# A change to a kernel

A Trainium2 kernel in Tile. Each change is traced through the code before it is run; then its result is given, and at the end why.

## The inputs

From the reference program:

~~~python
kernel_name = 'mk_xattn_seq_d4_seqx_r4_3a6ed1'
~~~

The reference program's inputs, by name, type and shape:

~~~text
x: float32 [4, 1024, 288]
ctx_1152: float32 [4, 64, 288]
mask_BxSxS2_ff0: float32 [4, 1024, 64]
L0_xattn_ln1_g: float32 [288]
L0_xattn_ln1_b: float32 [288]
L0_xattn_wq1: float32 [288, 288]
L0_xattn_bq1: float32 [288]
L0_xattn_wk1: float32 [288, 288]
L0_xattn_bk1: float32 [288]
L0_xattn_wv1: float32 [288, 288]
L0_xattn_bv1: float32 [288]
L0_xattn_wo1: float32 [288, 288]
L0_xattn_bo1: float32 [288]
L0_xattn_ln2_g: float32 [288]
L0_xattn_ln2_b: float32 [288]
L0_xattn_wq2: float32 [288, 288]
L0_xattn_bq2: float32 [288]
L0_xattn_wk2: float32 [288, 288]
L0_xattn_bk2: float32 [288]
L0_xattn_wv2: float32 [288, 288]
L0_xattn_bv2: float32 [288]
L0_xattn_wo2: float32 [288, 288]
L0_xattn_bo2: float32 [288]
L0_xattn_ln3_g: float32 [288]
L0_xattn_ln3_b: float32 [288]
L0_xattn_wfc1: float32 [1152, 288]
L0_xattn_bfc1: float32 [1152]
L0_xattn_wfc2: float32 [288, 1152]
L0_xattn_bfc2: float32 [288]
L1_xattn_Wq: float32 [288, 288]
L1_xattn_Wk: float32 [288, 288]
L1_xattn_Wv: float32 [288, 288]
L1_xattn_Wo: float32 [288, 288]
L1_xattn_Wk_vip: float32 [288, 288]
L1_xattn_Wv_vip: float32 [288, 288]
L1_xattn_Wo_vip: float32 [288, 288]
L2_xattn_ln1_g: float32 [288]
L2_xattn_ln1_b: float32 [288]
L2_xattn_Wq1: float32 [288, 288]
L2_xattn_Wk1: float32 [288, 288]
L2_xattn_Wv1: float32 [288, 288]
L2_xattn_Wo1: float32 [288, 288]
L2_xattn_bo1: float32 [288]
L2_xattn_ln2_g: float32 [288]
L2_xattn_ln2_b: float32 [288]
L2_xattn_Wq2: float32 [288, 288]
L2_xattn_Wk2: float32 [288, 288]
L2_xattn_Wv2: float32 [288, 288]
L2_xattn_Wo2: float32 [288, 288]
L2_xattn_bo2: float32 [288]
L2_xattn_ln3_g: float32 [288]
L2_xattn_ln3_b: float32 [288]
L2_xattn_Wff1: float32 [288, 2304]
L2_xattn_bff1: float32 [2304]
L2_xattn_Wff2: float32 [1152, 288]
L2_xattn_bff2: float32 [288]
L3_xattn_ln1_g: float32 [288]
L3_xattn_ln1_b: float32 [288]
L3_xattn_wq1: float32 [288, 288]
L3_xattn_bq1: float32 [288]
L3_xattn_wk1: float32 [288, 288]
L3_xattn_bk1: float32 [288]
L3_xattn_wv1: float32 [288, 288]
L3_xattn_bv1: float32 [288]
L3_xattn_wo1: float32 [288, 288]
L3_xattn_bo1: float32 [288]
L3_xattn_ln2_g: float32 [288]
L3_xattn_ln2_b: float32 [288]
L3_xattn_wq2: float32 [288, 288]
L3_xattn_bq2: float32 [288]
L3_xattn_wk2: float32 [288, 288]
L3_xattn_bk2: float32 [288]
L3_xattn_wv2: float32 [288, 288]
L3_xattn_bv2: float32 [288]
L3_xattn_wo2: float32 [288, 288]
L3_xattn_bo2: float32 [288]
L3_xattn_ln3_g: float32 [288]
L3_xattn_ln3_b: float32 [288]
L3_xattn_wfc1: float32 [1152, 288]
L3_xattn_bfc1: float32 [1152]
L3_xattn_wfc2: float32 [288, 1152]
L3_xattn_bfc2: float32 [288]
~~~

## The kernel

This version passes the check below. Parts that the changes do not touch are left out, as marked.

~~~python
import math
from contextlib import ExitStack, contextmanager
import concourse.bass as bass
import concourse.tile as tile
from concourse import mybir, bass_isa
from concourse.masks import make_identity
from concourse._compat import with_exitstack
F32 = mybir.dt.float32
BF16 = mybir.dt.bfloat16
I32 = mybir.dt.int32
AF = mybir.ActivationFunctionType
ALU = mybir.AluOpType
AX = mybir.AxisListType
PSUM = bass.MemoryType.PSUM
P = 128
B, S, C, H, D, T, FF = 4, 1024, 288, 16, 18, 64, 1152
NTB = S // P
NT = B * NTB
CK, NC3 = 96, 3
HP = 32
NG = 4
N_VIP = T - 4
MAGIC = 12582912.0
SCALE = 1.0 / math.sqrt(D)
N_TERMS = 6
EXP, GELU = "exp", "gelu"
CB = (C + N_TERMS) // NC3
class Net:
# ... lines 29 to 32 left out
        self.wk = None
# ... lines 34 to 49 left out
    def work(self, name, bufs=2):
        outer = self.wk
        with self.tc.tile_pool(name=name, bufs=bufs) as self.wk:
            yield
        self.wk = outer
    def ps2(self):
        return self.pa.tile([P, 2, 512], F32, tag="A", name="ps2")
    def ps1(self, dt=F32):
        return self.pb.tile([P, 512 if dt == F32 else 1024], dt, tag="B", name="ps1")
    def tmp(self, n, tag, dt=F32):
        return self.wk.tile([P, n], dt, tag=tag, name=tag)
# ... lines 61 to 72 left out
        st = self.stat([P, NTB, 6], "st")
# ... lines 74 to 81 left out
        nc.scalar.activation(y, y, AF.Exp, scale=-0.5)
# ... lines 83 to 115 left out
        kc = n // width
        am = self.stat([P, 1], "am")
        nc.vector.tensor_reduce(am, h, AX.X, ALU.max, apply_absolute_value=True)
        sc = self.stat([P, 1], "sc")
# ... lines 120 to 126 left out
        qT = self.wk.tile([width, kc, P], BF16, tag=f"qT{n}", name="qT")
# ... lines 128 to 143 left out
            "T": pool.tile([width, n_in // width, n_out + 1], BF16, name=f"{name}T"),
# ... lines 145 to 150 left out
    def quant_weight(self, pool, w, wd, bias, col0=0):
# ... lines 152 to 154 left out
        width, kc, _ = w["T"].shape
# ... lines 156 to 175 left out
            q = self.wk.tile([CK, n_in], BF16, tag=f"wq{n_in}", name="wq")
# ... lines 177 to 191 left out
        for vec, key in ((zw, "zw"), (nsw, "nsw")):
# ... lines 193 to 210 left out
        kc = lhs.shape[1]
# ... lines 212 to 228 left out
        ps = self.ps1()
# ... lines 230 to 233 left out
    def row_tile(self, ap, i):
        return ap[i * HP : (i + 1) * HP]
    def scores_qk(self, qT, kT, g, qt, i):
        ps = self.ps2()
# ... lines 238 to 248 left out
        for pr in range(2):
# ... lines 250 to 278 left out
        ps = self.ps1()
# ... lines 280 to 284 left out
    def pad_tile(self, pool, name, one=False):
# ... lines 286 to 301 left out
    def ctx_keys_T(self, kbd, pairs, bias=None):
# ... lines 303 to 331 left out
        ps = self.ps2()
# ... lines 333 to 374 left out
    def quant_self(self, L, w):
        tc, nc = self.tc, self.nc
        with tc.tile_pool(name=f"{L}aw", bufs=1) as wp, tc.tile_pool(name=f"{L}at", bufs=1) as at:
# ... lines 378 to 381 left out
            with tc.tile_pool(name=f"{L}an", bufs=2) as np_, self.work(f"{L}anw"):
# ... lines 383 to 385 left out
            with tc.tile_pool(name=f"{L}ep", bufs=3) as ep, self.work(f"{L}ak"):
# ... lines 387 to 394 left out
    def quant_ctx(self, L, w, ctxT, mask):
        tc, nc = self.tc, self.nc
        with ExitStack() as es:
            wp = es.enter_context(tc.tile_pool(name=f"{L}cw", bufs=1))
            ct = es.enter_context(tc.tile_pool(name=f"{L}ct", bufs=1))
# ... lines 400 to 408 left out
            kbd = ct.tile([P, B, NG, 4 * T], F32, name="kbd")
            vbd = ct.tile([P, B, 8, 2 * D], F32, name="vbd")
            nc.gpsimd.memset(vbd, 0.0)
            with tc.tile_pool(name=f"{L}cn", bufs=2) as np_, self.work(f"{L}cnw"):
# ... lines 413 to 470 left out
    def quant_ff(self, L, w, out):
        tc, nc = self.tc, self.nc
        x = self.x
        with ExitStack() as es:
# ... lines 475 to 479 left out
            with tc.tile_pool(name=f"{L}fn", bufs=1) as np_, self.work(f"{L}fnw"):
# ... lines 481 to 573 left out
    def vip_block(self, w, ctxT):
        tc, nc = self.tc, self.nc
        x = self.x
        with (
            tc.tile_pool(name="vw", bufs=1) as wp,
            tc.tile_pool(name="vt", bufs=2) as vt,
            self.work("vk"),
        ):
            wq = self.load_w(wp, w["Wq"], NG * P, "wq")
# ... lines 583 to 587 left out
            kbd = wp.tile([P, B, NG, 4 * T], F32, name="kbd")
            vbd = [wp.tile([P, B, 8, 2 * D], F32, name=f"vbd{n}") for n in range(2)]
            parts = (slice(0, N_VIP), slice(N_VIP, T))
            with tc.tile_pool(name="vn", bufs=1) as np_:
# ... lines 592 to 615 left out
            for b in range(B):
                for hf in range(2):
                    t0 = b * NTB + hf * 4
                    xT = vt.tile([CK, NC3, 512], F32, tag="xT", name="xT")
                    for j in range(4):
                        self.transpose_f32(xT[:, :, j * P : (j + 1) * P], x[:, t0 + j, :], CK, NC3)
                    qT = vt.tile([P, NG, 512], F32, tag="qT", name="qT")
# ... lines 623 to 692 left out
        nc.vector.tensor_reduce(nmn, src, AX.X, ALU.min, negate=True)
# ... lines 694 to 713 left out
        nc.scalar.activation(z, z, AF.Exp, scale=-1.0)
# ... lines 715 to 721 left out
        ps = self.ps1()
# ... lines 723 to 730 left out
    def fq_self_attn(self, w):
        tc, nc = self.tc, self.nc
        with ExitStack() as es:
# ... lines 734 to 741 left out
            with tc.tile_pool(name="f1w", bufs=1) as wp, tc.tile_pool(name="f1n", bufs=2) as np_:
# ... lines 743 to 763 left out
            sums = gp.tile([P, NT, H], F32, name="sums")
            at, ld, ep = pool("f1a", 1), pool("f1l", 2), pool("f1e", 3)
# ... lines 766 to 771 left out
                qT = at.tile([P, NG, S], F32, tag="qT", name="qT")
# ... lines 773 to 851 left out
    def fq_ctx_attn(self, w, ctxT):
        tc, nc = self.tc, self.nc
        with ExitStack() as es:
# ... lines 855 to 862 left out
            kbd = gp.tile([P, B, NG, 4 * T], F32, name="kbd")
# ... lines 864 to 866 left out
            with tc.tile_pool(name="f2n", bufs=1) as np_:
# ... lines 868 to 900 left out
            with tc.tile_pool(name="f2w", bufs=1) as wp:
                g2 = self.load_bc(wp, w["ln2_g"], C, "g2")
                b2 = self.load_bc(wp, w["ln2_b"], C, "b2")
                wq = self.load_w(wp, w["Wq2"], C, "wq")
# ... lines 905 to 919 left out
            sums = gp.tile([P, NT, H], F32, name="sums")
# ... lines 921 to 945 left out
            for t in range(NT):
# ... lines 947 to 952 left out
                nc.scalar.activation(e, ps, AF.Exp)
                pb = self.wk.tile([P, H, T], BF16, tag="exb", name="exb")
                nc.vector.tensor_scalar(pb, e, MAGIC, MAGIC, ALU.add, ALU.subtract)
                ssum = self.stat([P, H], "ssum")
                nc.vector.tensor_reduce(ssum, pb, AX.X, ALU.add)
                nc.vector.tensor_scalar(ssum, ssum, kq["zp"][:, 1:2], None, ALU.mult)
                eT = self.probs_T(pb.rearrange("p h k -> p (h k)"))
# ... lines 960 to 967 left out
    def fq_ff(self, w):
# ... lines 969 to 971 left out
        with (
            tc.tile_pool(name="f3w", bufs=1) as wp,
            tc.tile_pool(name="f3t", bufs=2) as ft,
            self.work("f3k"),
        ):
# ... lines 977 to 983 left out
            for b in range(B):
                stats = self.ln_stats(b, 1e-5)
                for hf in range(2):
                    hT = ft.tile([CK, NC3, 512], F32, tag="hT", name="hT")
                    for j in range(4):
                        h = self.ln_apply(b, hf * 4 + j, stats, g3, b3)
                        self.transpose_f32(hT[:, :, j * P : (j + 1) * P], h, CK, NC3)
                    u = ft.tile([P, nf, 512], F32, tag="u", name="u")
                    for f in range(nf):
# ... lines 993 to 1003 left out
                        nc.scalar.activation(
                            gl, ps[:, 0, :], AF.Gelu, bias=bf1[:, nf + f : nf + f + 1]
# ... lines 1006 to 1009 left out
                    for j in range(4):
                        t = b * NTB + hf * 4 + j
# ... lines 1012 to 1017 left out
        self.tc, self.nc, self.wk = net.tc, net.nc, None
        for k in ("cp", "sm", "idf", "idb", "ones", "x"):
            setattr(self, k, getattr(net, k))
class Fast(Net):
    R_MIN, R_MAX = 1e-30, 1e25
    def __init__(self, ctx, tc):
# ... lines 1024 to 1028 left out
        self.tiny = self.cp.tile([P, 1], F32, name="tiny")
        self.nc.vector.memset(self.tiny, 1e-8)
        self.nc.vector.memset(self.bad, 0.0)
    def verdict(self):
        nc = self.nc
        s = self.cp.tile([P, 1], F32, name="bads")
        nc.vector.tensor_reduce(s, self.bad, AX.X, ALU.max)
# ... lines 1036 to 1041 left out
    def psum8(self, name):
        with self.tc.tile_pool(name=f"{name}p", bufs=8, space=PSUM) as self.pb:
            yield
    def watch_range(self, lo, hi, t, name):
        nc = self.nc
        p = t.shape[0]
        ext = self.sm.tile([p, 2], F32, tag="ext", name=name)
        nc.vector.tensor_reduce(ext[:, 0:1], t, AX.X, ALU.max)
        nc.vector.tensor_reduce(ext[:, 1:2], t, AX.X, ALU.min)
        nc.vector.tensor_scalar(ext[:, 0:1], ext[:, 0:1], hi, None, ALU.is_gt)
        nc.vector.tensor_scalar(ext[:, 1:2], ext[:, 1:2], lo, None, ALU.is_lt)
        n = self.n_bad
        self.n_bad += 1
        nc.vector.tensor_tensor(self.bad[:p, n : n + 1], ext[:, 0:1], ext[:, 1:2], ALU.max)
    @staticmethod
    def weave(gens, width, every):
        gens, active, rounds = list(gens), [], 0
        while gens or active:
            if gens and len(active) < width and (rounds % every == 0 or not active):
                active.append(gens.pop(0))
            rounds += 1
            for g in list(active):
# ... lines 1064 to 1109 stand in the diff
        kc = (n + terms) // width
        if am is None:
# ... lines 1112 to 1118 stand in the diff
        for j in range(m):
            t = h[:, j, :]
            nc.vector.tensor_scalar(t, t, rs[:, j : j + 1], MAGIC, ALU.mult, ALU.add)
# ... lines 1122 to 1129 stand in the diff
        per, most = (2, kc) if kc == NC3 else (1, 5)
        for j0 in range(0, m, per):
            for c0 in range(0, kc, most):
                r = min(most, kc - c0)
                ps = self.ps1(BF16)
                for j in range(per):
                    for c in range(r):
                        k = j * r + c
                        nc.tensor.transpose(
                            ps[:width, k * P : (k + 1) * P],
                            q[:, j0 + j, (c0 + c) * width : (c0 + c + 1) * width],
                            self.idb,
                        )
                nc.scalar.copy(
                    qT[:, c0 : c0 + r, j0 * P : (j0 + per) * P].rearrange(
                        "p c (a t) -> p a c t", a=per
# ... lines 1146 to 1152 stand in the diff
    def norm_stats_of(self, t0, m, eps):
        nc = self.nc
        st = self.stat([P, NTB, 6], "st")[:, :m]
        mv = self.stat([P, NTB, 2], "mv")[:, :m]
        for j in range(m):
            nc.vector.bn_stats(st[:, j, :], self.x[:, t0 + j, :])
            nc.vector.bn_aggr(mv[:, j, :], st[:, j, :])
# ... lines 1160 to 1176 left out
    def norm_apply(self, h, t, stats, g, beta, t0=None):
        nc = self.nc
        rstd, nmr = stats
        j = t % NTB if t0 is None else t - t0
        nc.scalar.activation(
            h, self.x[:, t, :], AF.Identity, bias=nmr[:, j : j + 1], scale=rstd[:, j : j + 1]
# ... lines 1183 to 1185 left out
    def round_levels(self, h, tag):
        nc = self.nc
        _, m, n = h.shape
        sc = self.sm.tile([P, m], F32, tag=f"sc{tag}", name="sc", bufs=10)
        nc.vector.tensor_reduce(sc, h, AX.X, ALU.max, apply_absolute_value=True)
# ... lines 1191 to 1199 left out
    def turn_levels(self, q, width, qT):
        nc = self.nc
        _, m, n = q.shape
        kc = n // width
        ps = self.ps1(BF16)
        for j in range(m):
            for c in range(kc):
                k = j * kc + c
# ... lines 1208 to 1210 left out
        nc.scalar.copy(
            qT.rearrange("p c (a t) -> p a c t", a=m),
            ps[:width, : m * kc * P].rearrange("p (a c t) -> p a c t", a=m, c=kc),
        )
    def level_weight(self, pool, np_, parts, n_in, width, name, p=CK, spread=True):
        nc = self.nc
        n_out = sum(wd.shape[0] for wd, _ in parts)
        kc = n_in // width
        w = {"T": pool.tile([width, kc, n_out], BF16, name=f"{name}T")}
# ... lines 1220 to 1223 left out
        for wd, bias in parts:
            no = wd.shape[0]
            oc = no // p
            if spread:
                nc.gpsimd.dma_start(w["b"][:, col0 : col0 + no], bias.partition_broadcast(P))
# ... lines 1229 to 1232 left out
            nc.vector.tensor_reduce(mx, wn, AX.X, ALU.max)
            nc.vector.tensor_reduce(mn, wn, AX.X, ALU.min)
# ... lines 1235 to 1249 left out
            for c in range(oc):
# ... lines 1251 to 1253 left out
                q = self.wk.tile([p, n_in], BF16, tag=f"wq{n_in}", name="wq")
                nc.vector.tensor_scalar(q, t, hi[:, c : c + 1], None, ALU.min)
                for k0 in range(0, kc, 8):
                    m = min(8, kc - k0)
# ... lines 1258 to 1291 left out
    def level_pieces(self, np_, wd, n_in, width, p, put, sw, bias=None):
# ... lines 1293 to 1295 left out
        kc = (n_in + extra) // width
        per = max(1, 1152 // n_in)
# ... lines 1298 to 1303 left out
        for c0 in range(0, oc, per):
# ... lines 1305 to 1310 left out
            st = self.sm.tile([P, 6, 4], F32, tag="wps", name="wps", bufs=2)
# ... lines 1312 to 1332 left out
            for n in range(len(runs) + 1):
                now = ahead
# ... lines 1335 to 1375 left out
    def ctx_aside(self, w, ctxT, mask, cw, np_):
# ... lines 1377 to 1391 left out
        wq, wo = cw["wq"], cw["wo"]
# ... lines 1393 to 1475 left out
    def self_aside(self, w, sw, np_):
        nc = self.nc
        st = np_.tile([P, 2 * NG + 2 * NC3], F32, name="ssw")
        at = 0
# ... lines 1480 to 1495 left out
        ps = self.ps1()
# ... lines 1497 to 1504 left out
    def psum_attn(self, name):
        with (
            self.tc.tile_pool(name=f"{name}s", bufs=3, space=PSUM) as self.pa,
            self.tc.tile_pool(name=f"{name}b", bufs=2, space=PSUM) as self.pb,
        ):
            yield
    def quant_self(self, L, w, beside, ready):
        tc, nc = self.tc, self.nc
        with ExitStack() as es:
            pool = lambda name, bufs: es.enter_context(tc.tile_pool(name=name, bufs=bufs))
            wp, at = pool(f"{L}aw", 1), pool(f"{L}at", 2)
# ... lines 1516 to 1520 left out
                    m = {"T": wp.tile([CK, NC3, NG * P], BF16, name=f"w{k}1T")}
# ... lines 1522 to 1543 left out
            ep = pool(f"{L}ep", 6)
            es.enter_context(self.work(f"{L}ak"))
            ext = wp.tile([P, 2, 2 * B * NG], F32, name="sext")
# ... lines 1547 to 1574 left out
            def values(b):
                st = state[b]
# ... lines 1577 to 1593 left out
            def operands(b, g):
                st = state[b]
# ... lines 1596 to 1619 left out
            def output(b):
                a = state[b]["a"]
                now = None
                for j in range(0, NTB + 2, 2):
# ... lines 1624 to 1637 left out
                    now = ahead
# ... lines 1639 to 1661 left out
            state = {}
# ... lines 1663 to 1674 left out
            late, done = [], []
            def weigh(b, g, qh, kt, es_):
                st = state[b]
# ... lines 1678 to 1689 left out
                if done and kt == 1:
                    turn_heads()
                if kt == NTB - 1:
                    o = self.tmp(512, "oT")
                    nc.vector.tensor_copy(o, acc)
                    done.append((b, g, qh, o))
            def turn_heads():
                b, g, qh, o = done.pop()
                heads_done(b, g, qh, o)
                if (g, qh) == (NG - 1, 1):
                    side.append(output(b))
# ... lines 1701 to 1703 left out
            for b in range(B):
                state[b]["a"] = at.tile([P, NTB, C], F32, tag="a", name="a")
                for g in range(NG):
                    if g + 1 < NG:
                        side.insert(0, operands(b, g + 1))
                    elif b + 1 < B:
                        while side:
                            step()
                        side.append(operands(b + 1, 0))
                    if g == 1 and b + 1 < B:
                        side.append(levels(b + 1))
                        side.append(values(b + 1))
                    qT, kT = state[b]["qk", g]
                    for qh in range(2):
                        for kt in range(NTB):
                            pss = [self.ps2() for _ in range(2)]
                            for i in range(4):
                                nc.tensor.matmul(
                                    pss[i // 2][:, i % 2, :],
                                    lhsT=self.row_tile(kT, i)[:, kt * P : (kt + 1) * P],
                                    rhs=self.row_tile(qT, i)[:, qh * 512 : (qh + 1) * 512],
# ... lines 1725 to 1728 left out
                            for ps in pss:
                                e = ep.tile([P, 2, 512], F32, tag="e", name="e")
                                nc.scalar.activation(e, ps, AF.Exp, scale=SCALE)
                                es_.append(e)
                            late.append((b, g, qh, kt, es_))
                            if len(late) > 1:
                                weigh(*late.pop(0))
                            step()
            while late:
                weigh(*late.pop(0))
            turn_heads()
            run(spare)
            while side:
                step()
            self.watch_range(self.R_MIN, self.R_MAX, ext.rearrange("p a n -> p (a n)"), "wt")
    def stored_weight(self, pool, T_, sw, bias, name):
        nc = self.nc
        n = T_.shape[2]
        w = {"T": pool.tile(list(T_.shape), BF16, name=f"{name}T")}
        nc.sync.dma_start(w["T"], T_)
        for k, v in (("sw", sw), ("b", bias)):
            if v is None:
                continue
# ... lines 1752 to 1754 left out
    def quant_net(self, L, w, ctxT, mask, out, ready=None, vip=None):
        tc, nc = self.tc, self.nc
        with ExitStack() as es:
            pool = lambda name, bufs=1, **k: es.enter_context(
                tc.tile_pool(name=name, bufs=bufs, **k)
            )
            wp, dr = pool(f"{L}cv"), pool(f"{L}cd", space=bass.MemoryType.DRAM)
            cw = {
                "wq": {
                    "T": wp.tile([CK, NC3, NG * P], BF16, name="wq2T"),
# ... lines 1765 to 1769 left out
                "kbd": dr.tile([P, B, NG, 2 * T], F32, name="kbdd"),
# ... lines 1771 to 1781 left out
            self.quant_self(L, w, beside, ready)
# ... lines 1783 to 1791 left out
            first = next(ctx)
# ... lines 1793 to 1797 left out
            tops = fp.tile([P, NT], F32, name="tops")
            ctx_gens = [first] + [next(ctx) for _ in range(2 * B - 1)]
            cw["ext"] = rext
            ff_gens = self.ff_stage(g3, b3, w1, w2, tops, out, nb + 1)
            stages = [
                (ctx_gens, nb, lambda i, d: True, None),
                (ff_gens, nb + 1, lambda i, d: i // 2 in d[0], None),
            ]
            if vip:
# ... lines 1807 to 1816 stand in the diff
                es.enter_context(self.work(f"{L}rk"))
                parts = self.key_parts(vp)
                prep, vk = ExitStack(), []
                pk = prep.enter_context(tc.tile_pool(name="vn", bufs=1))
# ... lines 1821 to 1838 stand in the diff
            else:
                self.pb = pool(f"{L}p", 8, space=PSUM)
                es.enter_context(self.work(f"{L}rk"))
            self.run_stages(stages)
            for n, (t, what) in enumerate(
                ((rext, "wt"),) + (((ext, "vwx"),) if vip else ())
# ... lines 1845 to 1849 left out
    def ctx_stage(self, cw, g2, b2, pool, nb):
        nc = self.nc
        wq, wo, kb = cw["wq"], cw["wo"], cw["kb"]
        keys = {}
        def fetch(b):
            kbd = pool.tile([P, NG, 2 * T], F32, tag="kbd", name="kbd")
            vbd = pool.tile([P, 8, 2, HP], F32, tag="vbd", name="vbd")
            nc.sync.dma_start(kbd, cw["kbd"][:, b])
            nc.sync.dma_start(vbd, cw["vbd"][:, b])
            keys[b] = kbd, vbd
        def tokens(b, hf):
            t0 = b * NTB + hf * 4
            if hf == 0:
# ... lines 1863 to 1883 stand in the diff
                g = n
                if g < NG:
                    ps = self.ps1()
                    for k in range(NC3):
                        nc.tensor.matmul(
                            ps,
                            lhsT=wq["T"][:, k, g * P : (g + 1) * P],
                            rhs=hT[:, k, :],
                            start=(k == 0),
                            stop=(k == NC3 - 1),
# ... lines 1894 to 1903 stand in the diff
                        ps = self.ps1()
                        nc.tensor.matmul(
                            ps, lhsT=kbd[rows, g, :], rhs=qs[g][rows, :], start=True, stop=True
                        )
# ... lines 1908 to 1914 stand in the diff
                    for pr in range(2):
                        nc.tensor.matmul(
                            ps[pr * 64 : (pr + 1) * 64, :],
                            lhsT=vbd[:, 2 * g + pr].rearrange("p r d -> p (r d)"),
                            rhs=es_[g][:, pr, :],
                            start=True,
                            stop=True,
# ... lines 1922 to 1928 stand in the diff
                    for j in range(4):
                        cols = slice(j * P, (j + 1) * P)
                        nc.tensor.transpose(ps[:, cols], os_[g][:, cols], self.idf)
                    o = ps.rearrange("p (t i d) -> p t i d", t=4, i=4)
# ... lines 1933 to 1938 left out
                        ALU.mult,
                    )
                    m = (2 * b + hf) * NG + g
                    rf = r.rearrange("p t i o -> p (t i o)")
# ... lines 1943 to 1954 stand in the diff
    def ff_stage(self, g3, b3, w1, w2, tops, out, nb):
        nc = self.nc
        x = self.x
        stats = {}
# ... lines 1959 to 1974 stand in the diff
            for j in range(2):
                for n in range(3):
                    cols = slice(n * 384, (n + 1) * 384)
                    ps = self.ps1()
                    self.mm(ps[:, :384], hT[:, :, j * P : (j + 1) * P], w1["T"], n * 384, (n + 1) * 384)
                    nc.vector.tensor_tensor_reduce(
                        out=ff[:, j, cols],
                        in0=ps[:, :384],
                        in1=w1["sw"][:, cols],
                        scale=1.0,
                        scalar=-3e38,
                        op0=ALU.mult,
# ... lines 1987 to 2008 stand in the diff
        for j in range(sc.shape[1]):
            cols.append(self.tmp(P, "scol"))
            self.nc.vector.tensor_scalar(cols[j], self.ones, sc[:, j : j + 1], None, ALU.mult)
        return cols
    def over_tokens(self, sc, srep=None, cols=None):
        nc = self.nc
        m = sc.shape[1]
        ps = self.ps1()
# ... lines 2017 to 2021 left out
        if srep is None:
# ... lines 2023 to 2025 left out
    def pair_keys(self, kbd, pairs, bias=None):
        nc = self.nc
        for g in range(NG):
# ... lines 2029 to 2039 left out
            for i in range(4):
                rows = slice(i * HP, (i + 1) * HP)
                c0 = i % 2 * T
                dst = kbd[rows, :, g, c0 : c0 + T]
                src = ps[rows, : B * T].rearrange("p (b k) -> p b k", b=B)
                if bias is None:
                    nc.vector.tensor_copy(dst, src)
                else:
                    nc.vector.tensor_scalar(dst, src, bias[rows, g : g + 1], None, ALU.add)
    def prob_shift(self, gp, tp, top, sums, step):
# ... lines 2050 to 2053 left out
        r = tp.tile([P, NT * H], F32, name="rs")
# ... lines 2055 to 2062 left out
        parts = gp.tile([P, 3, NT * H], BF16, name="parts")
        for k in range(3):
            nc.vector.tensor_copy(parts[:, k, :], u)
            if k < 2:
                nc.vector.tensor_tensor(u, u, parts[:, k, :], ALU.subtract)
        return pd, parts
    def add_shift(self, qT, sp, parts, t):
        nc = self.nc
        for k in range(3):
            nc.gpsimd.tensor_copy(
                sp[:, :, D + k : D + k + 1], parts[:, k, t * H : (t + 1) * H].unsqueeze(2)
            )
        ps = self.ps1(BF16)
# ... lines 2076 to 2087 left out
        ps = self.ps1()
# ... lines 2089 to 2101 left out
    def product4(self, outs, lhs, rhs):
# ... lines 2103 to 2108 left out
        for i, o in enumerate(outs):
            nc.tensor.matmul(
                o,
                lhsT=self.row_tile(lhs(i), i)[:, 2, :],
                rhs=self.row_tile(rhs(i), i)[:, 2, :],
# ... lines 2114 to 2116 left out
    def key_parts(self, pool):
        nc = self.nc
        one = pool.tile([P, 4], F32, name="kp1")
# ... lines 2120 to 2133 left out
        sel = pool.tile([P, 2, P], F32, name="kps")
        nc.vector.memset(ind, 0.0)
        nc.vector.memset(flat, 0.0)
        for k in range(2):
# ... lines 2138 to 2143 left out
            nc.scalar.copy(sel[:, k, :], ps[:, :P])
        return ind.rearrange("p a k d s -> p a (k d s)"), sel
    def vip_aside(self, w, ctxT, vd, np_):
        nc = self.nc
        own = []
        for n, keys in enumerate((slice(0, N_VIP), slice(N_VIP, T))):
# ... lines 2150 to 2154 left out
            own.append(c)
# ... lines 2156 to 2160 left out
        def spread(dst, pairs):
# ... lines 2162 to 2172 left out
            for i in range(4):
                rows = slice(i * HP, (i + 1) * HP)
# ... lines 2175 to 2178 left out
        for g in range(NG):
            wk = [columns(n, g, f"wk{n}") for n in ("Wk", "Wk_vip")]
            wv = [columns(n, g, f"wv{n}") for n in ("Wvp", "Wv_vipp")]
            wos = []
            for n in ("Wop", "Wo_vipp"):
                wos.append(np_.tile([P, C], F32, tag=n, name=n))
                nc.sync.dma_start(wos[-1], w[n][g * P : (g + 1) * P, :])
# ... lines 2186 to 2199 stand in the diff
                for n in range(2):
                    for pr in range(2):
                        rows = slice(pr * 64, (pr + 1) * 64)
                        nc.tensor.matmul(
                            pss[pr][:, :C],
                            lhsT=ts[1 + n][rows, b, :],
                            rhs=wos[n][rows, :],
                            start=(n == 0),
                            stop=(n == 1),
                        )
# ... lines 2210 to 2251 stand in the diff
                    ps[c * 32 : (c + 1) * 32, :],
                    lhsT=ind[:, k, :],
                    rhs=e[:, 4 * k + c, :],
                    start=(k == 0),
                    stop=(k == 1),
# ... lines 2257 to 2281 stand in the diff
                    ps[:, :C],
                    lhsT=e[:, m, j * P : (j + 1) * P],
                    rhs=vo[:, m, :],
# ... lines 2285 to 2294 stand in the diff
        with ExitStack() as es:
            pool = lambda name, bufs, **k: es.enter_context(tc.tile_pool(name=name, bufs=bufs, **k))
            gp, dr = pool("f1g", 1), pool("f1d", 1, space=bass.MemoryType.DRAM)
            raw = [dr.tile([P, NTB, 3 * C], F32, name=f"raw{b}") for b in range(B)]
            rawq = [dr.tile([P, NTB, C], F32, name=f"rawq{b}") for b in range(B)]
            kept = {
                "kbd4": [P, B, NG, 4 * T], "kbd": [P, B, NG, 2 * T], "vbd": [P, B, 8, 2, HP]
            }
            keep = {k: dr.tile(n, BF16, name=f"d{k}") for k, n in kept.items()}
            mx = gp.tile([P, NT, 3], F32, name="mx")
            nmn = gp.tile([P, NT, 3], F32, name="nmn")
            qmx = gp.tile([P, NT, 1], F32, name="qmx")
            qmn = gp.tile([P, NT, 1], F32, name="qmn")
            kq = {}
            side = []
            def aside(n=1):
                while side and n:
                    if next(side[0], side) is side:
# ... lines 2313 to 2315 left out
            def context(np_):
                t = {k: np_.tile(n, BF16, name=k) for k, n in kept.items()}
                kbd4, kbd, vbd = (t[k] for k in kept)
# ... lines 2319 to 2363 left out
                for i in range(4):
                    rows = slice(i * HP, (i + 1) * HP)
# ... lines 2366 to 2368 left out
                    nc.gpsimd.tensor_copy(kbd[rows, :, :, c0 : c0 + T], src)
                    yield
                for b in range(B):
# ... lines 2372 to 2374 left out
                    for r in range(2):
                        rows = slice(r * T, (r + 1) * T)
# ... lines 2377 to 2383 left out
            with (
                self.psum("f1p"),
                tc.tile_pool(name="f1w", bufs=1) as wp,
                tc.tile_pool(name="f1n", bufs=2) as np_,
                self.work("f1k"),
            ):
# ... lines 2390 to 2393 left out
                side.append(context(wp))
# ... lines 2395 to 2419 left out
    def fq_passes(self, w, q, step, raw, rawq, qmx, qmn, side, aside):
        tc, nc = self.tc, self.nc
        with ExitStack() as es:
# ... lines 2423 to 2431 left out
            tp = tops.enter_context(tc.tile_pool(name="f1m", bufs=1))
            top = tp.tile([P, NT, H], F32, name="top")
            sums = tp.tile([P, NT, H], F32, name="sums")
            with (
                tc.tile_pool(name="f1l", bufs=3) as ld,
                tc.tile_pool(name="f1a", bufs=1) as at,
                tc.tile_pool(name="f1e", bufs=4) as ep,
                tc.tile_pool(name="f1x", bufs=3, space=PSUM) as self.pa,
                tc.tile_pool(name="f1y", bufs=2, space=PSUM) as self.pb,
            ):
# ... lines 2442 to 2473 left out
                for b in range(B):
                    ahead = levels(b + 1) if b + 1 < B else None
                    for g in range(NG):
                        for qt in range(NTB):
# ... lines 2478 to 2484 left out
                            for pr in range(2):
# ... lines 2486 to 2488 left out
                                for j, sc in enumerate(scs):
                                    nc.scalar.activation(
# ... lines 2491 to 2493 left out
                                        scale=rstep,
# ... lines 2495 to 2499 left out
            with tops:
                pd, parts = self.prob_shift(gp, tp, top, sums, step)
# ... lines 2502 to 2505 left out
            at, ot, ep = pool("f1o", 1), pool("f1q", 2), pool("f1p", 2)
# ... lines 2507 to 2592 left out
            late = []
# ... lines 2594 to 2610 left out
    def fq_tail(self, w, kq, keep, rawq, mx, nmn, beside):
        tc, nc = self.tc, self.nc
        with ExitStack() as es:
# ... lines 2614 to 2617 left out
            kt = {k: gp.tile(keep[k][1], BF16, name=k) for k in ("kbd", "vbd")}
            qb = [dr.tile([P, NG, S], BF16, name=f"qb{b}") for b in range(B)]
            with (
                self.psum8("f2"),
                tc.tile_pool(name="f2q", bufs=1) as qp,
                self.work("f2k0", 3),
            ):
# ... lines 2625 to 2628 left out
                sums = qp.tile([P, NT, H], F32, name="sums")
# ... lines 2630 to 2642 left out
                for t in range(NT):
# ... lines 2644 to 2659 left out
                    for m in range(2):
# ... lines 2661 to 2669 left out
                        nc.scalar.activation(
# ... lines 2671 to 2673 left out
                            scale=rstep,
# ... lines 2675 to 2681 left out
                pd, parts = self.prob_shift(gp, qp, top, sums, step)
# ... lines 2683 to 2700 left out
            def probs(t0):
                b, j0 = divmod(t0, NTB)
# ... lines 2703 to 2743 left out
            def forward(t0):
# ... lines 2745 to 2758 left out
                for f0 in range(0, nf, 2):
                    fs = range(f0, min(f0 + 2, nf))
                    cols = [c for f in fs for c in (nf + f, f)]
                    pss = [self.pf.tile([P, 512], F32, tag="F", name="psf") for _ in cols]
# ... lines 2763 to 2795 left out
            for t0 in range(0, NT, 4):
                gens = [probs(t0)] + ([forward(before), some(8)] if before is not None else [])
# ... lines 2798 to 2806 left out
    def scores_pair(self, qT, kT, g, qt, pr):
        pss = [self.ps2() for _ in range(2)]
# ... lines 2809 to 2819 left out
    def attend_levels(self, ep, qT, keys, v, b, qh, oT, step, late, aside):
# ... lines 2821 to 2837 left out
        for g in range(NG):
            kz = keys(g)
            for kt in range(NTB):
                pss = [self.ps2() for _ in range(2)]
# ... lines 2842 to 2857 left out
                if len(late) > 2:
                    st = late.pop(0)
# ... lines 2860 to 2862 left out
def tile_blocks(ctx: ExitStack, tc: tile.TileContext, a: dict, out: bass.AP):
# ... lines 2864 to 2873 left out
    with tc.tile_pool(name="L3sd", bufs=1, space=bass.MemoryType.DRAM) as dr:
        ready = {k: dr.tile([CK, NC3, NG * P], BF16, name=f"d{k}") for k in "qk"}
        ready |= {k: dr.tile([CK, NC3, C], BF16, name=f"d{k}") for k in "vo"}
        ready |= {f"s{k}": dr.tile([P, NG], F32, name=f"ds{k}") for k in "qk"}
        ready |= {f"s{k}": dr.tile([C], F32, name=f"ds{k}") for k in "vo"}
# ... lines 2879 to 2881 left out
    with tc.If(again > 0):
        gen = General(net)
# ... lines 2884 to 2948 left out
~~~

## The check

Each version is built for the chip and then run in the instruction-level simulator with its race detector on. The run must end, and the outputs must be finite and agree with the reference within bounds. A version can fail by a data race, a semaphore race, a deadlock, NaN or inf, wrong values, a read of memory that it has not written, or a refusal by the build. The simulator fills memory that was never written with NaN and refuses most reads of bytes that still belong to an earlier tile. Tile gives a tile its slot at its first write; tiles of one tag take their slots in the order in which the code first writes them, while other ready work may be reordered; a deadlock over slots is found when the kernel is built.

## Change 1, to the kernel above

~~~diff
--- before.py
+++ after.py
@@ -1064,46 +1064,48 @@
                 if next(g, gens) is gens:
                     active.remove(g)
     def run_stages(self, stages):
-        state = [{"gens": list(st[0]), "next": 0, "busy": 0, "done": set()} for st in stages]
-        active, mode, idle = [], None, 0
+        state = [{"next": 0, "busy": 0, "done": set()} for _ in stages]
+        active, mode, now = [], None, 0.0
         def begin():
             for st, sg in zip(state, stages):
                 while (
                     st["busy"] < sg[1]
-                    and st["next"] < len(st["gens"])
+                    and st["next"] < len(sg[0])
                     and sg[2](st["next"], [x["done"] for x in state])
                 ):
-                    active.append([st, sg, st["next"], st["gens"][st["next"]], None, 0])
+                    n = st["next"]
+                    active.append({"st": st, "sg": sg, "n": n, "at": now, "kind": None})
                     st["next"] += 1
                     st["busy"] += 1
+            active.sort(key=lambda a: stages.index(a["sg"]))
         begin()
         while active:
-            moved = False
-            for a in list(active):
-                st, sg, n, gen, want, _ = a
-                if want is not None and want != mode:
-                    a[5] += 1
-                    continue
-                moved = moved or want is not None
-                outer = self.pb, self.wk
-                if sg[3]:
-                    self.pb, self.wk = sg[3]()
-                said = next(gen, gen)
-                self.pb, self.wk = outer
-                a[4], a[5] = (None if said is gen else said), 0
-                if said is gen:
-                    active.remove(a)
-                    st["busy"] -= 1
-                    st["done"].add(n)
-            waits = [a for a in active if a[4] is not None and a[4] != mode]
-            if waits and (
-                mode is None
-                or len(waits) == len(active)
-                or max(a[5] for a in waits) > (2 if not moved else 6)
-            ):
-                mode = max(waits, key=lambda a: a[5])[4]
+            ready = [a for a in active if a["at"] <= now]
+            if not ready:
+                now = min(a["at"] for a in active)
+                continue
+            late = [a for a in ready if a["kind"] not in (None, mode)]
+            same = [a for a in ready if a["kind"] in (None, mode)]
+            if late and (not same or now - min(a["at"] for a in late) > 6.0):
+                a = min(late, key=lambda a: a["at"])
+                mode = a["kind"]
+            else:
+                a = same[0]
+            outer = self.pb, self.wk
+            if a["sg"][3]:
+                self.pb, self.wk = a["sg"][3]()
+            said = next(a["sg"][0][a["n"]], None)
+            self.pb, self.wk = outer
+            if said is None:
+                active.remove(a)
+                a["st"]["busy"] -= 1
+                a["st"]["done"].add(a["n"])
+            else:
+                now += said[0]
+                a["at"] = now + said[1]
+                a["kind"] = said[2] if len(said) > 2 else None
             begin()
-        assert all(len(st["done"]) == len(st["gens"]) for st in state)
+        assert all(len(st["done"]) == len(sg[0]) for st, sg in zip(state, stages))
     def levels(self, h, am, width, tag, terms=0, bufs=2):
         nc = self.nc
         _, m, n = h.shape
@@ -1112,7 +1114,7 @@
             am = self.stat([P, m], f"am{tag}")
             nc.vector.tensor_reduce(am, h, AX.X, ALU.max, apply_absolute_value=True)
         sc = self.sm.tile([P, m], F32, tag=f"sc{tag}", name="sc", bufs=6)
-        nc.scalar.activation(sc, am, AF.Identity, bias=self.tiny, scale=1.0 / 127.0)
+        nc.vector.tensor_scalar(sc, am, 1.0 / 127.0, 1e-8, ALU.mult, ALU.add)
         rs = self.stat([P, m], f"rs{tag}")
         nc.vector.reciprocal(rs, sc)
         q = self.wk.tile([P, m, n + terms], BF16, tag=f"q{tag}", name="q", bufs=bufs)
@@ -1122,8 +1124,7 @@
             nc.scalar.activation(q[:, j, :n], t, AF.Identity, bias=self.nmagic)
         if terms:
             self.three_parts(rs, [q[:, :, n + a : n + b] for a, b in ((0, 3), (3, 5), (5, 6))])
-        yield
-        yield
+        yield 0, 6.0 if kc == n // P else 5.0
         qT = self.wk.tile(
             [width, kc, m * P], BF16, tag=f"qT{tag}", name="qT", bufs=bufs
         )
@@ -1146,7 +1147,7 @@
                     ),
                     ps[:width, : per * r * P].rearrange("p (a c t) -> p a c t", a=per, c=r),
                 )
-            yield
+            yield 0.07 * per * kc, 1.5 if j0 + per == m else 0
         return qT, sc
     def norm_stats(self, b, eps):
         return self.norm_stats_of(b * NTB, NTB, eps)
@@ -1807,10 +1808,12 @@
                 vw = vip
                 vp = pool("vw")
                 wq = self.load_w3(vp, vw["Wq3"], NG * P, "wq")
-                ext = vp.tile([P, 2, 8], F32, name="vext")
+                ext = vp.tile([P, 2, NT // 2], F32, name="vext")
                 vd = {
                     "kbd": dr.tile([P, B, NG, 2 * T], F32, name="vkbd"),
                     "vo": dr.tile([P, B, 8, C], F32, name="vvo"),
+                    "batch": -1,
+                    "users": 0,
                 }
                 self.pb = pool(f"{L}pq", 4, space=PSUM)
                 vb = pool(f"{L}pv", 4, space=PSUM)
@@ -1821,18 +1824,16 @@
                 def vip_pools():
                     if not vk:
                         prep.close()
-                        vk.append(pool("vk"))
+                        vk.append(pool("vk", 2))
                     return vb, vk[0]
                 stages += [
                     ([self.vip_aside(vw, ctxT, vd, pk)], 1, lambda i, d: True, lambda: (vb, pk)),
                     (
                         [
-                            self.vip_tokens(b, hf, wq, vd, parts, ext)
-                            for b in range(B)
-                            for hf in range(2)
+                            self.vip_tokens(t0, wq, vd, parts, ext) for t0 in range(0, NT, 2)
                         ],
-                        1,
-                        lambda i, d: {2 * i, 2 * i + 1} <= d[1] and 0 in d[2],
+                        2,
+                        lambda i, d: i in d[1] and 0 in d[2],
                         vip_pools,
                     ),
                 ]
@@ -1863,21 +1864,20 @@
                 fetch(b)
             kbd, vbd = keys[b]
             stats = self.norm_stats_of(t0, 4, 1e-5)
-            yield
+            yield 0, 7.0
             h = self.wk.tile([P, 4, C], F32, tag="h", name="h", bufs=nb)
             for j in range(4):
                 self.norm_apply(h[:, j, :], t0 + j, stats, g2, b2, t0)
                 if j % 2:
-                    yield
-            yield
+                    yield 0, 1.0 if j == 1 else 9.0
             hT, sc = yield from self.levels(h, None, CK, "x", 0, nb)
             srep = self.wk.tile([P, 512], F32, tag="srep", name="srep", bufs=nb)
             for j in (0, 2):
                 two = sc[:, j : j + 2]
                 cols = self.scale_cols(two)
-                yield
+                yield 0, 1.0
                 self.over_tokens(two, srep[:, j * P : (j + 2) * P], cols)
-            yield
+            yield 0.8, 1.0
             a = self.wk.tile([P, 4, C], F32, tag="h", name="a", bufs=nb)
             qs, es_, os_ = {}, {}, {}
             for n in range(NG + 3):
@@ -1894,10 +1894,9 @@
                         )
                     qs[g] = self.wk.tile([P, 512], F32, tag="qcT", name="qcT")
                     nc.vector.tensor_tensor(qs[g], ps, srep, ALU.mult)
-                    yield
+                    yield 0.65, 0 if n else 1.0, EXP if n else None
                 g = n - 1
                 if 0 <= g < NG:
-                    yield EXP
                     e = es_[g] = self.wk.tile([P, 2, 512], F32, tag="ec", name="ec")
                     for pr in range(2):
                         rows = slice(pr * 64, (pr + 1) * 64)
@@ -1908,7 +1907,7 @@
                         nc.scalar.activation(
                             e[:, pr, :], ps, AF.Exp, bias=kb[:, b, g, pr : pr + 1], scale=SCALE
                         )
-                    yield
+                    yield 0.9, 0 if n > 1 else 1.0
                 g = n - 2
                 if 0 <= g < NG:
                     ps = self.ps1()
@@ -1922,7 +1921,7 @@
                         )
                     os_[g] = self.wk.tile([P, 512], F32, tag="oTc", name="oTc")
                     nc.scalar.copy(os_[g], ps)
-                    yield
+                    yield 0.9, 0.5
                 g = n - 3
                 if 0 <= g < NG:
                     ps = self.ps1()
@@ -1943,12 +1942,11 @@
                     nc.vector.tensor_reduce(cw["ext"][:, 0, m : m + 1], rf, AX.X, ALU.max)
                     nc.vector.tensor_reduce(cw["ext"][:, 1, m : m + 1], rf, AX.X, ALU.min)
                     self.add_bias(t0 + g, wo["b"])
-                    yield
+                    yield 0.8, 0.5 if n + 1 < NG + 3 else 1.5
             aT, sc = yield from self.levels(a, None, CK, "x", 0, nb)
-            yield
             for j in range(4):
                 self.level_residual(aT, sc, wo, t0 + j, j)
-                yield
+                yield 0.4, 0.0 if j < 3 else 1.5
         for b in range(B):
             for hf in range(2):
                 yield tokens(b, hf)
@@ -1959,16 +1957,14 @@
         def tokens(t0):
             if t0 % 4 == 0:
                 stats[t0] = self.norm_stats_of(t0, 4, 1e-5)
-                yield
+                yield 0, 7.0
             h = self.wk.tile([P, 2, C], F32, tag="fh", name="h", bufs=nb)
             s0 = t0 // 4 * 4
             for j in range(2):
                 self.norm_apply(h[:, j, :], t0 + j, stats[s0], g3, b3, s0)
                 self.add_bias(t0 + j, w2["b"])
-            yield
-            yield
+            yield 0, 6.0
             hT, sc = yield from self.levels(h, None, CB, "y", N_TERMS, nb)
-            yield
             ff = self.wk.tile([P, 2, FF], F32, tag="ff", name="ff", bufs=nb)
             tops3 = self.stat([P, 2, 3], "tops3")
             top = self.stat([P, 2], "top")
@@ -1987,22 +1983,23 @@
                         op1=ALU.max,
                         accum_out=tops3[:, j, n : n + 1],
                     )
-                yield
+                if j == 0:
+                    yield 1.5, 0
             nc.vector.tensor_reduce(top, tops3, AX.X, ALU.max)
             nc.vector.tensor_tensor(top, top, sc, ALU.mult)
-            yield GELU
+            yield 1.5, 2.5, GELU
             for j in range(2):
                 nc.scalar.activation(ff[:, j, :], ff[:, j, :], AF.Gelu, scale=sc[:, j : j + 1])
             am = tops[:, t0 : t0 + 2]
             nc.scalar.activation(am, top, AF.Gelu)
-            yield
+            yield 0, 3.5
             fT, fc = yield from self.levels(ff, am, P, "f", 0, nb)
             for j in range(2):
                 t = t0 + j
                 self.level_residual(fT, fc, w2, t, j)
                 if out is not None:
                     nc.sync.dma_start(out[t * P : (t + 1) * P, :], x[:, t, :])
-                yield
+                yield 1.1, 0 if j == 0 else 1.5
         return [tokens(t) for t in range(0, NT, 2)]
     def scale_cols(self, sc):
         cols = []
@@ -2186,14 +2183,13 @@
             ts = [np_.tile([P, B, 2 * T], F32, tag=f"t{n}", name=f"t{n}") for n in range(3)]
             for t in ts:
                 nc.gpsimd.memset(t, 0.0)
-            yield
-            yield
+            yield 0, 4.0
             spread(ts[0], list(zip(own, wk)))
             nc.sync.dma_start(vd["kbd"][:, :, g, :], ts[0])
-            yield
+            yield 2.6, 0
             for n in range(2):
                 spread(ts[1 + n], [(own[n], wv[n])])
-                yield
+                yield 1.3, 0 if n == 0 else 1.5
             for b in range(B):
                 vt = np_.tile([P, 2, C], F32, tag="vt", name="vt", bufs=2)
                 pss = [self.ps1() for _ in range(2)]
@@ -2210,42 +2206,52 @@
                 nc.scalar.copy(vt[:, 0, :], pss[0][:, :C])
                 nc.vector.tensor_copy(vt[:, 1, :], pss[1][:, :C])
                 nc.sync.dma_start(vd["vo"][:, b, 2 * g : 2 * g + 2, :], vt)
-                yield
-    def vip_tokens(self, b, hf, wq, vd, parts, ext):
+                yield 1.0, 0.5 if b + 1 < B or g + 1 < NG else 3.0
+    def vip_tokens(self, t0, wq, vd, parts, ext):
         nc = self.nc
         x = self.x
         ind, sel = parts
-        t0 = b * NTB + hf * 4
-        n = b * 2 + hf
-        if hf == 0:
-            kbd = self.wk.tile([P, NG, 2 * T], F32, tag="kbd", name="kbd")
-            vo = self.wk.tile([P, 8, C], F32, tag="vo", name="vo")
-            nc.sync.dma_start(kbd, vd["kbd"][:, b])
-            nc.sync.dma_start(vo, vd["vo"][:, b])
-            vd["now"] = kbd, vo
-        kbd, vo = vd["now"]
-        xT = self.wk.tile([P, 3, 512], F32, tag="xT", name="xT")
-        for j in range(4):
+        b, n, w = t0 // NTB, t0 // 2, 2 * P
+        xT = self.wk.tile([P, 3, w], F32, tag="xT", name="xT")
+        for j in range(2):
             self.width_T(xT[:, :, j * P : (j + 1) * P], x[:, t0 + j, :])
-            yield
-        qT = self.wk.tile([P, NG, 512], F32, tag="qT", name="qT")
-        pss = [self.ps1() for _ in range(NG)]
+            yield 0.9, 0 if j == 0 else 1.2
+        qT = self.wk.tile([P, NG, w], F32, tag="qT", name="qT")
+        pss = [self.ps1()[:, :w] for _ in range(NG)]
         self.product4(pss, lambda g: wq[:, :, g * P : (g + 1) * P], lambda g: xT)
         for g in range(NG):
             nc.scalar.copy(qT[:, g, :], pss[g])
-        yield
-        e = self.wk.tile([P, 8, 512], F32, tag="ev", name="ev")
+        yield 3.9, 0.7, EXP
+        while vd["users"] and vd["batch"] != b:
+            yield 0, 1.0, EXP
+        if not vd["users"] and vd["batch"] != b:
+            kbd = self.wk.tile([P, NG, 2 * T], F32, tag="kbd", name="kbd", bufs=1)
+            vo = self.wk.tile([P, 8, C], F32, tag="vo", name="vo", bufs=1)
+            nc.sync.dma_start(kbd, vd["kbd"][:, b])
+            nc.sync.dma_start(vo, vd["vo"][:, b])
+            vd["now"], vd["batch"] = (kbd, vo), b
+            vd["users"] = 1
+            yield 0, 2.5, EXP
+        else:
+            vd["users"] += 1
+        kbd, vo = vd["now"]
+        e = self.wk.tile([P, 8, w], F32, tag="ev", name="ev")
         for g in range(NG):
-            yield EXP
+            ps = self.ps1()
             for pr in range(2):
                 rows = slice(pr * 64, (pr + 1) * 64)
-                ps = self.ps1()
                 nc.tensor.matmul(
-                    ps, lhsT=kbd[rows, g, :], rhs=qT[rows, g, :], start=True, stop=True
-                )
-                nc.scalar.activation(e[:, 2 * g + pr, :], ps, AF.Exp, scale=SCALE)
-        yield
-        ps = self.ps1()
+                    ps[:, pr * w : (pr + 1) * w],
+                    lhsT=kbd[rows, g, :],
+                    rhs=qT[rows, g, :],
+                    start=True,
+                    stop=True,
+                )
+            nc.scalar.activation(
+                e[:, 2 * g : 2 * g + 2, :].rearrange("p k t -> p (k t)"), ps, AF.Exp, scale=SCALE
+            )
+            yield (0.5, 0, EXP) if g + 1 < NG else (0.5, 0.7)
+        ps = self.ps1()[:, :w]
         for k in range(2):
             for c in range(4):
                 nc.tensor.matmul(
@@ -2257,25 +2263,25 @@
                 )
         r = xT[:, 0, :]
         nc.vector.reciprocal(r, ps)
+        yield 0.9, 2.3
+        for k in range(2):
+            for d in range(2):
+                ps = self.ps1()
+                for c in range(2 * d, 2 * d + 2):
+                    nc.tensor.matmul(
+                        ps[:, c % 2 * w : (c % 2 + 1) * w],
+                        lhsT=self.row_tile(sel, c)[:, k, :],
+                        rhs=self.row_tile(r, c),
+                        start=True,
+                        stop=True,
+                    )
+                m = 4 * k + 2 * d
+                ep = e[:, m : m + 2, :].rearrange("p k t -> p (k t)")
+                nc.vector.tensor_tensor(ep, ep, ps, ALU.mult)
+            yield 0.7, 0 if k == 0 else 1.3
         nc.vector.tensor_reduce(ext[:, 0, n : n + 1], r, AX.X, ALU.max)
         nc.vector.tensor_reduce(ext[:, 1, n : n + 1], r, AX.X, ALU.min)
-        yield
-        yield
-        for k in range(2):
-            pss = [self.ps1() for _ in range(4)]
-            for c in range(4):
-                nc.tensor.matmul(
-                    pss[c],
-                    lhsT=self.row_tile(sel, c)[:, k, :],
-                    rhs=self.row_tile(r, c),
-                    start=True,
-                    stop=True,
-                )
-            for c in range(4):
-                ep = e[:, 4 * k + c, :]
-                nc.vector.tensor_tensor(ep, ep, pss[c], ALU.mult)
-            yield
-        for j in range(4):
+        for j in range(2):
             ps = self.ps1()
             for m in range(8):
                 nc.tensor.matmul(
@@ -2285,10 +2291,12 @@
                     start=(m == 0),
                     stop=(m == 7),
                 )
-                if m % 4 == 3:
-                    yield
+                if m == 3:
+                    yield 1.95, 0
             xt = x[:, t0 + j, :]
             nc.vector.tensor_tensor(xt, xt, ps[:, :C], ALU.add)
+            yield 1.95, 0
+        vd["users"] -= 1
     def fq_attn(self, w, ctxT, beside):
         tc, nc = self.tc, self.nc
         x = self.x
~~~

### Trace

1. The hunks in order.
 - `run_stages`: a clock scheduler replaces the round robin. It only affects code order.
 - `levels`: `sc` moves from ScalarE to a VectorE `tensor_scalar`, and yields carry times.
 - `quant_net`: `vext` becomes [P, 2, 16], `vd` gets `batch` and `users`, `vk` gets two buffers, and the vip stage has 16 generators, width 2.
 - `ctx_stage`, `ff_stage`, `vip_aside`: yields only.
 - `vip_tokens`: 256-column tiles, `kbd`/`vo` with `bufs=1`, score pairs in one `ps`, `sel` products in one `ps`, and the reduces moved.

2. Does the scheduler finish? A finished generator gives `None`. Every printed yield in stage generators gives a tuple, so `said is None` means the end. With no ready entry, `now` jumps to the smallest `at`. With ready entries, either `same` is non-empty or `late` is, so one is taken. Closed.

3. Can an ff generator read `stats[s0]` before it exists? Generator 0 (t0=0) and generator 1 (t0=2) begin together with equal `at`. The sort is stable, so 0 runs first and sets `stats[0]` before its first yield. Bias adds to x come after that segment in code. The same holds for generators 14 and 15, with `stats[28]`. Closed.

4. Does the vip condition match? `i in d[1]`: ff generator i does t0=2i, and vip generator i does t0=2i, tiles 2i and 2i+1. Generator 15 does 30 and 31. `0 in d[2]` is the aside, whose DMAs fill `vd["kbd"]` and `vd["vo"]`. `ext` column n = t0 // 2 runs 0 to 15, so all 32 entries are written. The reduces read `r`, which the later segments do not rewrite.

5. Can `kbd` be replaced under a user? Generator 0: users=0, batch=-1, so it allocates, and batch=0, users=1. Generator 1: batch equals b, so users=2. Generator 4 (t0=8, b=1) beside generator 3 waits while `users` is nonzero, yielding with `at` = now+1. Generator 3 runs meanwhile and decrements at its end. Only then is the new tile first written, after all old readers in code order. If users=0 and the batch is equal, the count is raised and the old tile stays. The one slot is never asked for ahead of its readers. Closed.

6. Vip slots. SBUF per partition: xT 2×3072, qT 2×4096, ev 2×8192 is 30720 bytes, as 6144+8192+16384 was before. `kbd` and `vo` keep one slot. Temporaries of `width_T` are in lines left out. PSUM: `vb` has four banks. One generator may hold a half-finished `ps` at `if m == 3: yield` while the other asks for four in `product4`. The fourth waits for a bank to come free, such as the holder's after its remaining four matmuls and the VectorE add. Those are not first writes of that tag and can be scheduled earlier, so the bank returns. No cycle appears.

7. The ctx ring. `qcT` and `ec` are held across yields by several generators, as their live ranges allow before too. The count `nb` is left out, so no exhaustive sum is possible. Taking two generators and four banks, one blocked `qcT` product (1 bank) plus one blocked score pair (2 banks) leaves one for the AV product that frees `ec`. No failure is shown.

8. `levels`: `tensor_scalar(sc, am, 1.0 / 127.0, 1e-8, mult, add)` has SBUF operands and computes the same formula as scale plus `tiny`. Legal.

9. The score pair in `vip_tokens`. `ps = self.ps1()` is one [P, 512] F32 tile: 2048 bytes, one bank. For pr=0: `rows` = 0:64, output `ps[:, 0:256]`. For pr=1: `rows` = 64:128, output `ps[:, 256:512]`. Is anything between these two? The lhsT of the first starts at partition 0 with K=64, and the second at partition 64 with K=64. These are different row tiles of the array. Both outputs cover all four quadrants of the same bank.
 The exponential waits for both, but no wait stands between the two matmuls. Both are TensorE instructions, so they have queue order only. The PSUM page of the Trainium skill says that different row tiles may not access one bank at the same time, that software must synchronise them, and that such writes raise `PSUM_COLLISION`. The TensorE page says that matmuls in distinct row groups run concurrently, starting about 4 ns apart. With 256 columns each, they overlap in time. Disjoint columns do not help, since the rule is by bank. The removed lines took `ps = self.ps1()` inside the `pr` loop, so each row tile had its own bank.

10. Could the accumulate bits also go wrong there? Each matmul has `start=True, stop=True`, so the second clears bits over the bank, not data. The values themselves would stand, and only the collision remains.

11. The `sel` products. For k=0, d=0: c=0 writes `ps[:, 0:256]` from partitions 0:32, and c=1 writes `ps[:, 256:512]` from partitions 32:64. d=1 pairs 64:96 and 96:128. Each pair is two row tiles of 32 rows into one bank with nothing between them. The old code had four banks in `pss`, one per c. This is the same fault, four times per generator.

12. Other bank uses. The `ind` matmuls use all 128 rows and separate column tiles, output `ps[c*32:(c+1)*32]`; different column tiles may share a bank. `product4` takes one `ps` per i. The final products use K=128. None repeats the fault.

13. Ranking. Scheduler order, `users`, slots and stats close. The pairs of steps 9 and 11 occur in every vip generator, first at g=0 of t0=0, on every schedule that leaves the two matmuls adjacent, and Tile places no wait between them. The values would otherwise be right, so the likely report is a PSUM bank conflict between two row tiles.

Verdict before the run: it fails with a data race (chance of passing: 10 in 100).

### Result

The version failed with a data race.

~~~text
PsumBankConflict: PSUM bank conflict (core 0): PE WRITE(ps1_8402) and the earlier PE WRITE(ps1_8402) both use PSUM bank 6, partitions 0-31, and nothing orders them: the earlier instruction is PE instruction #4317 and engine PE is only synchronized with PE instructions through #4289. PSUM collision: two Tensor Engine matmuls from different row tiles (stationary operands at SBUF partitions 0 and 64, tiling mode 64x128) write the same PSUM bank quadrant (partitions 0-127 and 0-127) without ordering. The PE array runs different row tiles of one tiling mode concurrently; on trn2 this is NRT error 1004 (PSUM_COLLISION) at 4 or more fp32 columns per matmul and silently wrong sums at 1-2 columns.
Prior Instruction I-8403 :  PE Matmult wait:S[Activation_49]>=725 out=[dt.float32@ps1_8402_set:[[512, 128], [1, 256]]] in=[dt.float32@qT_8359_set:[[1024, 64], [1, 256]], dt.float32@kbd_8397_set:[[512, 64], [1, 128]]] start_tensor_calc=True stop_tensor_calc=True tile_size=(64, 128) tile_position=(0, 0) 
Current Instruction I-8404 :  PE Matmult out=[dt.float32@ps1_8402_set+256:[[512, 128], [1, 256]]] in=[dt.float32@qT_8359_set+65536:[[1024, 64], [1, 256]], dt.float32@kbd_8397_set+32768:[[512, 64], [1, 128]]] start_tensor_calc=True stop_tensor_calc=True tile_size=(64, 128) tile_position=(64, 0)  update:S[PE_49]+=2
~~~

## Trying a fix

Step 9 found this: I-8403 and I-8404 are the `pr` matmuls, tile positions (0, 0) and (64, 0), in bank 6 through `ps1_8402`. Step 11's `sel` pairs share the slip. Here each bank is to serve one row tile; pairing over `g` and `k` keeps full banks.

~~~diff
--- before.py
+++ after.py
@@ -2239,15 +2239,19 @@
         for g in range(NG):
             ps = self.ps1()
-            for pr in range(2):
-                rows = slice(pr * 64, (pr + 1) * 64)
+            g0, pr = g // 2 * 2, g % 2
+            rows = slice(pr * 64, (pr + 1) * 64)
+            for d in range(2):
                 nc.tensor.matmul(
-                    ps[:, pr * w : (pr + 1) * w],
-                    lhsT=kbd[rows, g, :],
-                    rhs=qT[rows, g, :],
+                    ps[:, d * w : (d + 1) * w],
+                    lhsT=kbd[rows, g0 + d, :],
+                    rhs=qT[rows, g0 + d, :],
                     start=True,
                     stop=True,
                 )
             nc.scalar.activation(
-                e[:, 2 * g : 2 * g + 2, :].rearrange("p k t -> p (k t)"), ps, AF.Exp, scale=SCALE
+                e.rearrange("p (g r) t -> p g r t", r=2)[:, g0 : g0 + 2, pr, :],
+                ps.rearrange("p (d t) -> p d t", d=2),
+                AF.Exp,
+                scale=SCALE,
             )
             yield (0.5, 0, EXP) if g + 1 < NG else (0.5, 0.7)
@@ -2265,10 +2269,10 @@
         nc.vector.reciprocal(r, ps)
         yield 0.9, 2.3
-        for k in range(2):
-            for d in range(2):
+        for d in range(2):
+            for c in range(2 * d, 2 * d + 2):
                 ps = self.ps1()
-                for c in range(2 * d, 2 * d + 2):
+                for k in range(2):
                     nc.tensor.matmul(
-                        ps[:, c % 2 * w : (c % 2 + 1) * w],
+                        ps[:, k * w : (k + 1) * w],
                         lhsT=self.row_tile(sel, c)[:, k, :],
                         rhs=self.row_tile(r, c),
@@ -2276,8 +2280,7 @@
                         stop=True,
                     )
-                m = 4 * k + 2 * d
-                ep = e[:, m : m + 2, :].rearrange("p k t -> p (k t)")
-                nc.vector.tensor_tensor(ep, ep, ps, ALU.mult)
-            yield 0.7, 0 if k == 0 else 1.3
+                ep = e.rearrange("p (k c) t -> p k c t", c=4)[:, :, c, :]
+                nc.vector.tensor_tensor(ep, ep, ps.rearrange("p (k t) -> p k t", k=2), ALU.mult)
+            yield 0.7, 0 if d == 0 else 1.3
         nc.vector.tensor_reduce(ext[:, 0, n : n + 1], r, AX.X, ALU.max)
         nc.vector.tensor_reduce(ext[:, 1, n : n + 1], r, AX.X, ALU.min)
~~~

Both matmuls into a bank now start at the same stationary partition, so queue order suffices, and the next row tile takes another live bank or waits for the reader. The counts of banks, exponentials and multiplies stay. The new risk is the strided indexing: planes `2 * g + pr` and `4 * k + c` must match, and by count they do. A later race that the stop hid remains possible, but passing is likelier. Chance of passing: 85 in 100.

The patched version passed the check.

The run confirms that both hunks together pass; the patched version was not run on a chip. The patch cures the fault: each bank now takes two writes from one row tile. The `sel` hunk was never tested alone, so its need rests on the rule. No part of the change is lost; only which two products share a bank differs.

## Why change 1 failed

The deciding rule is on the PSUM page of the Trainium skill: different row tiles may not access one bank at the same time, and software has to order them. Queue order is enough within one row tile. Before the change the lines were protected by a separate bank for every row tile. A chip would meet the fault too: the page measured error 1004 at 4 or more columns per matmul, and here there are 256.

The trace in hindsight. The verdict before the run was right. Steps 9 and 11 decide the case and hold; the run reported the pair of step 9 and stopped before it could report that of step 11. The sums recount: 6144 + 8192 + 16384 = 30720 bytes, 32 entries of `vext`, and four `sel` pairs per generator.

Step 6 left the temporaries of `width_T` unseen and relied on the scheduler moving the last four matmuls earlier; step 7 lacked `nb` and guessed at the ring. The race was reported in the run, after the build, and a deadlock over slots is found when the kernel is built, so the failing version had none. The patched version keeps the scheduler, the `users` count and the four-bank pool, and it was built and passed too.

To carry over. When a change packs several small matmul outputs into one PSUM bank, check the start partition of each stationary operand: outputs from different row tiles of one tiling mode that write the same bank quadrant need separate banks or an ordering between them, even at disjoint columns.
